# A change to a kernel

A Trainium2 kernel in raw Bass. Each change is traced through the code before it is run; then its result is given, and at the end why.

## The inputs

From the reference program:

~~~python
kernel_name = 'mk_xattn_ffn_d2_seqx_r8_992da3'
~~~

The reference program's inputs, by name, type and shape:

~~~text
x: float32 [128, 64, 128]
ctx_1024: float32 [128, 64, 128]
itok_BxS2_0_2047: int32 [128, 64]
mask_SxS2_bk1: bool [64, 64]
mask_BxS2_bf0: bool [128, 64]
L0_xattn_Wq: float32 [128, 128]
L0_xattn_bq: float32 [128]
L0_xattn_Wk: float32 [128, 128]
L0_xattn_bk: float32 [128]
L0_xattn_Wv: float32 [128, 128]
L0_xattn_bv: float32 [128]
L0_xattn_Wo: float32 [128, 128]
L0_xattn_bo: float32 [128]
L0_ffn_Wg: float32 [128, 8]
L0_ffn_W1: float32 [8, 128, 512]
L0_ffn_W2: float32 [8, 512, 128]
L1_xattn_Wq: float32 [128, 128]
L1_xattn_bq: float32 [128]
L1_xattn_Wk: float32 [128, 128]
L1_xattn_bk: float32 [128]
L1_xattn_Wv: float32 [128, 128]
L1_xattn_bv: float32 [128]
L1_xattn_Wo: float32 [128, 128]
L1_xattn_bo: float32 [128]
L1_ffn_W_fc: float32 [512, 128]
L1_ffn_W_proj: float32 [128, 512]
~~~

## The kernel

This version passes the check below. Parts that the changes do not touch are left out, as marked.

~~~python
from contextlib import ExitStack
import concourse.bass as bass
from concourse import mybir
ALU = mybir.AluOpType
ACT = mybir.ActivationFunctionType
AX = mybir.AxisListType
F32 = mybir.dt.float32
BF16 = mybir.dt.bfloat16
U8 = mybir.dt.uint8
U32 = mybir.dt.uint32
P = 128
BATCH, SEQ, DIM = 128, 64, 128
HEADS, HEAD = 16, 8
TOKENS = BATCH * SEQ
TILES = 4
CHUNK = TILES * P
CHUNKS = TOKENS // CHUNK
# ... lines 18 to 21 left out
EXPERTS, FF = 8, 512
FC = FF // P
SCALE = HEAD ** -0.5
EPS = 1e-5
MASKED = -3.0e38
TOP = 2
ROWS = 256
HALF_ROWS = ROWS // P
BLOCKS = (TOP * TOKENS + EXPERTS * (ROWS - 1)) // ROWS
REGION = TOKENS
# ... lines 32 to 37 stand in the diff
    with ctx:
        def sb(name, shape, dt=F32):
            return ctx.enter_context(nc.sbuf_tensor(name, shape, dt))
        def sem(name):
            return ctx.enter_context(nc.semaphore(name))
        bank = [ctx.enter_context(nc.psum_tensor(f"bank{i}", [P, 512], F32)) for i in range(8)]
        x = sb("x", [P, CHUNKS * TILES, DIM])
        ident = sb("ident", [P, P])
        identb = sb("identb", [P, P], BF16)
        head_mask = sb("head_mask", [P, HH])
        lower = sb("lower", [P, EXPERTS, EXPERTS])
        before = sb("before", [P, P])
        beforeb = sb("beforeb", [P, P], BF16)
        onesb = sb("onesb", [P, P], BF16)
        region = sb("region", [P, EXPERTS])
# ... lines 53 to 60 left out
        w_gate = sb("w_gate", [P, EXPERTS])
        w12 = sb("w12", [P, 2, EXPERTS, FF])
        w_fc = sb("w_fc", [P, FF])
        w_proj = sb("w_proj", [P, FC, DIM])
# ... lines 65 to 77 stand in the diff
        xT = sb("xT", [P, CHUNK])
        ctx_in = [sb(f"ctx_in{i}", [P, TILES, DIM]) for i in range(2)]
# ... lines 80 to 87 left out
        probsT = [sb(f"probsT{i}", [P, 4, P]) for i in range(2)]
# ... lines 89 to 94 stand in the diff
        rank = sb("rank", [P, TILES, EXPERTS])
        chosen = sb("chosen", [P, TOP, TILES, EXPERTS])
        selected = sb("selected", [P, TILES, EXPERTS], BF16)
        seen = sb("seen", [P, EXPERTS], BF16)
# ... lines 99 to 104 stand in the diff
        gexp = sb("gexp", [P, TILES, EXPERTS])
        top_exp = sb("top_exp", [P, TOP, TILES])
        row = sb("row", [P, TOP, TILES])
        to_row = sb("to_row", [P, TOP, TILES], U32)
        rows_to = sb("rows_to", [P, TOP, TILES], U32)
        row_of = sb("row_of", [P, CHUNKS, TOP * TILES])
# ... lines 111 to 113 left out
        weight_of = sb("weight_of", [P, CHUNKS, TOP * TILES])
        counts = sb("counts", [P, EXPERTS])
# ... lines 116 to 123 left out
        block_info = sb("block_info", [P, 3])
        block_row = sb("block_row", [1, P], U32)
        block_expert = sb("block_expert", [1, P], U32)
# ... lines 127 to 129 left out
        zeros = sb("zeros", [P, DIM])
# ... lines 131 to 146 left out
        by_expert = nc.dram_tensor("by_expert", (SCRATCH, DIM), F32).ap()
        results = nc.dram_tensor("results", (BLOCKS * ROWS, DIM), F32).ap()
        s_first = sem("s_first")
        s_const = sem("s_const")
        s_x = [sem(f"s_x{i}") for i in range(2)]
        s_out = [sem(f"s_out{i}") for i in range(2)]
        s_setup = sem("s_setup")
# ... lines 154 to 157 left out
        A = [dict() for _ in range(2)]
        for l in range(2):
            for name in ("ctx_in0", "ctx_in1", "ctx_turned", "x_turned", "k_made", "q_made", "v_made", "scores",
                         "turned", "pv", "o_turned", "wo", "ctx_evac", "x_evac", "k_evac", "k_ready", "q_ready",
# ... lines 162 to 169 stand in the diff
                                         "out")}
        block = ctx.enter_context(nc.Block())
        def tiles_of(t, c):
            return [t[:, bass.ds(c * TILES + j, 1), :].rearrange("p a d -> p (a d)") for j in range(TILES)]
# ... lines 174 to 180 stand in the diff
                sp.dma_start(dst, src, **how).then_inc(landed[0], 16)
            landed = [s_first]
            const(ident[:, :], d["ident"])
            const(head_mask[:, :], d["head_mask"])
            sp.dma_start(ctx_in[0][:, :, :], ctx_d[:, 0:TILES, :]).then_inc(A[0]["ctx_in0"], 16)
            sp.dma_start(x[:, 0:TILES, :], x_d[:, 0:TILES, :]).then_inc(s_x[0], 16)
# ... lines 187 to 216 left out
            with sp.Fori(0, CHUNKS // 2 - 1) as i:
                for p in range(2):
                    c = 2 * i + p
                    sp.wait_ge(s_x[p], 16 * (i + 1))
                    sp.dma_start(chunk_of(x, c + 2), chunk_of(x_d, c + 2)).then_inc(s_x[p], 16)
# ... lines 222 to 232 stand in the diff
                if turned is not None:
                    sp.wait_ge(E["turned"], turned)
# ... lines 235 to 257 left out
            for p in range(2):
                sp.wait_ge(s_out[p], 16 * (CHUNKS // 2))
        @block.vector
        def _(dve):
            dve.memset(q_masked[:, :, :, :], 0.0)
            for p in range(2):
# ... lines 264 to 270 stand in the diff
                    dve.memset(v_ext[p][64 * h2:64 * h2 + 64, :, :, h2 * (HEAD + 1) + HEAD], 1.0)
            dve.wait_ge(s_first, N_FIRST)
            dve.tensor_copy(identb[:, :], ident[:, :]).then_inc(s_setup, 1)
            def make_masks():
                dve.wait_ge(s_const, N_CONST)
# ... lines 276 to 283 left out
            def add_expert(c, slot, p, i):
                if slot == 0:
                    dve.wait_ge(E[f"gathered{p}"], 16 * TOP * TILES * (i + 1))
                for j, t in enumerate(tiles_of(x, c)):
                    k = slot * TILES + j
                    w = weight_of[:, bass.ds(c, 1), k:k + 1].rearrange("p a b -> p (a b)")
                    last = dve.scalar_tensor_tensor(out=t, in0=y_in[p][:, k, :], scalar=w, in1=t,
# ... lines 291 to 303 stand in the diff
                    dve.wait_ge(s["scores"], HALVES * c + u + 1)
# ... lines 305 to 310 left out
                def shift(u):
# ... lines 312 to 335 left out
                def residual(c, p):
                    dve.wait_ge(s["wo"], c + 1)
# ... lines 338 to 345 stand in the diff
                            invert_sums(c - 1, 3)
                        if u == 4:
                            invert_sums(c, 0)
                        if u == 6:
                            invert_sums(c, 1)
                        dve.drain()
                        mask_top(u)
                        shift(u)
                        if before is not None:
                            normalise()
                        if u == 2 and not first:
                            residual(c - 1, 1 - p)
                        if u == 0 and not last:
                            if l == 0:
                                dve.wait_ge(s_x[1 - p], 16 * i)
# ... lines 361 to 368 stand in the diff
                            mask_k(c + 1, 1 - p, (range(4, 6), range(6, 7), range(7, 8))[u - 3])
# ... lines 370 to 375 stand in the diff
                    dve.wait_ge(s_x[0], 16)
                take_stats(0)
# ... lines 378 to 482 stand in the diff
                              .broadcast_to([P, EXPERTS, n]), each(counts, n), ALU.is_lt)
            dve.tensor_tensor(tail[:, :, :], tail_rows[:, :, :], halves(counts), ALU.add)
# ... lines 485 to 496 left out
            dve.tensor_tensor(tail_to[:, :, :], tail[:, :, :], unused[:, :, :], ALU.add).then_inc(R["tails"], 1)
# ... lines 498 to 519 left out
            dve.tensor_scalar(block_info[:, 1:2], block_info[:, 1:2], 1.0 / REGION, None, ALU.mult)
            dve.drain()
# ... lines 522 to 529 stand in the diff
            for e in reversed(range(1, EXPERTS)):
                dve.tensor_scalar(moved_by[:, :, :], row_of[:, :, :], float(e * REGION), moved[:, e - 1:e],
# ... lines 532 to 535 left out
            dve.tensor_copy(result_row[:, :, :], row_of[:, :, :]).then_inc(R["result_rows"], 1)
# ... lines 537 to 622 left out
            finish(CHUNKS - 1, 1, CHUNKS // 2 - 1)
# ... lines 624 to 656 stand in the diff
                    gather(0, 0, True)
                    gather(1, 1, True)
# ... lines 659 to 685 stand in the diff
                    pool.indirect_dma_start(by_expert[:, :], bass.IndirectOffsetOnAxis(
                        ap=tail_to[:, k, e:e + 1], axis=0), zeros[:, :], None).then_inc(R["zeroed"], 16)
            def gather(c, p, first):
                if not first:
                    pool.wait_ge(E["added"], c - 1)
                rows = result_row[:, bass.ds(c, 1), :].rearrange("p a k -> p (a k)")
# ... lines 692 to 703 left out
# ... lines 704 to 715 stand in the diff
                s = A[l]
                def take_ctx(c):
                    act.wait_ge(s["ctx_turned"], c + 1)
                    copy(ctxT[:, :], bank[5][:, :]).then_inc(s["ctx_evac"], 1)
# ... lines 720 to 735 left out
                def take_x(c):
                    act.wait_ge(s["x_turned"], c + 1)
                    copy(xT[:, :], bank[5][:, :]).then_inc(s["x_evac"], 1)
# ... lines 739 to 759 left out
# ... lines 760 to 772 stand in the diff
                        norm(c + 1, s)
                    exponent(c, 3)
                    take_o(c, 0, 5)
                    if not last:
                        mask_k(c + 1, 1 - p, range(0, 2))
                    exponent(c, 4)
                    if not last:
                        take_x(c + 1)
                        mask_k(c + 1, 1 - p, range(2, 3))
                    exponent(c, 5)
                    if not last:
                        take_v(c + 1, 1 - p)
                    take_o(c, 1, 5)
                    if not last:
                        mask_k(c + 1, 1 - p, range(3, 4))
                    exponent(c, 6)
                    if not last:
# ... lines 790 to 795 stand in the diff
                mask_k(0, 0, range(HH // 2))
# ... lines 797 to 807 stand in the diff
                act.wait_ge(s["x_turned"], c + 1)
                copy(xT[:, :], bank[4][:, :]).then_inc(s["x_evac"], 1)
# ... lines 810 to 828 stand in the diff
# ... lines 829 to 892 left out
        def _(pe):
            pe.wait_ge(s_first, N_FIRST)
            pe.wait_ge(s_setup, 1)
            def turn(dst, src, done):
# ... lines 897 to 902 stand in the diff
# ... lines 903 to 961 left out
                def turn_o(c, j, b):
                    pe.wait_ge(s["o_norm"], TILES * c + j + 1)
                    pe.transpose(bank[b][:, 0:P], o_norm[:, :], ident[:, :]).then_inc(s["o_turned"], 1)
                def project_o(c, j, first=False):
                    if j == 0 and not first:
                        pe.wait_ge(s["residual"], c)
                    pe.wait_ge(s["o_evac"], TILES * c + j + 1)
# ... lines 969 to 975 stand in the diff
                            scores(c, p, u + 2)
                        if u == 0 and not first:
                            turn_o(c - 1, 3, 6)
                        if u == 1:
# ... lines 980 to 995 stand in the diff
                            weigh(c, p, 3)
                        if u == 5:
                            if not last:
                                make_v(c + 1)
                                pe.wait_ge(s["x_evac"], c + 2)
                            turn_o(c, 1, 5)
                            weigh(c, p, 4)
                        if u == 6:
                            project_o(c, 1)
                            if not last:
                                make_q(c + 1)
                            weigh(c, p, 5)
                        if u == 7:
                            if not last:
                                scores(c + 1, 1 - p, 0)
                                pe.wait_ge(s["v_ready"], c + 2)
                            turn_o(c, 2, 6)
                            weigh(c, p, 6)
                            if not last:
                                scores(c + 1, 1 - p, 1)
                            project_o(c, 2)
                            weigh(c, p, 7)
                pe.matmul(bank[7][:, 0:DIM], b_v[l][:, :].broadcast_to([P, P]), wo, start=True, stop=True)\
                  .then_inc(s["bias"], 1)
# ... lines 1020 to 1023 left out
# ... lines 1024 to 1070 stand in the diff
                pe.wait_ge(E[f"in{p}"], 16 * (i + 1))
# ... lines 1072 to 1190 left out
        "region": np.tile(np.arange(EXPERTS, dtype=np.float32) * REGION, (P, 1)),
# ... lines 1192 to 1205 left out
~~~

## The check

Each version is built for the chip and then run in the instruction-level simulator with its race detector on. The run must end, and the outputs must be finite and agree with the reference within bounds. A version can fail by a data race, a semaphore race, a deadlock, NaN or inf, wrong values, a read of memory that it has not written, or a refusal by the build. The simulator fills memory that was never written with NaN and refuses most reads of bytes that still belong to an earlier tile.

## Change 1, to the kernel above

~~~diff
--- before.py
+++ after.py
@@ -32,6 +32,8 @@
 SPARE = EXPERTS * REGION
 UNUSED = SPARE + ROWS
 SCRATCH = UNUSED + EXPERTS * ROWS
+RING = 4
+LOOPS = (CHUNKS - 4) // RING
 STEPS, BETA, THRESHOLD = 5, 0.9, 1.0
 def program(nc, d):
     ctx = ExitStack()
@@ -65,13 +67,13 @@
         pad_words = sb("pad_words", [P, CHUNKS * TILES, SEQ // 4], U32)
         attn_words = sb("attn_words", [P, SEQ // 4], U32)
         mask_add = sb("mask_add", [P, CHUNKS * TILES, SEQ], BF16)
-        stats = sb("stats", [P, TILES, 6])
-        meanvar = sb("meanvar", [P, TILES, 2])
+        stats = [sb(f"stats{i}", [P, TILES, 6]) for i in range(2)]
+        meanvar = [sb(f"meanvar{i}", [P, TILES, 2]) for i in range(2)]
         var = sb("var", [P, TILES])
         eps = sb("eps", [P, TILES])
-        shift = sb("shift", [P, TILES])
+        shift = [sb(f"shift{i}", [P, TILES]) for i in range(2)]
         power = sb("power", [P, TILES])
-        rstd = sb("rstd", [P, TILES])
+        rstd = [sb(f"rstd{i}", [P, TILES]) for i in range(2)]
         square = sb("square", [P, TILES])
         x_bias = [sb(f"x_bias{i}", [P, TILES, DIM]) for i in range(2)]
         xhat = sb("xhat", [P, TILES, DIM])
@@ -89,6 +91,8 @@
         rsum = sb("rsum", [P, HEADS])
         o_norm = sb("o_norm", [P, DIM])
         oT = sb("oT", [P, P])
+        routed = [sb(f"routed{i}", [P, TILES, DIM]) for i in range(RING)]
+        routedT = sb("routedT", [P, CHUNK])
         logits = sb("logits", [P, TILES, EXPERTS])
         above = sb("above", [P, TILES, EXPERTS, EXPERTS])
         equal = sb("equal", [P, TILES, EXPERTS, EXPERTS])
@@ -99,6 +103,7 @@
         tile_sum = sb("tile_sum", [P, EXPERTS])
         place = sb("place", [P, TILES, EXPERTS])
         picked = sb("picked", [P, TOP, TILES, EXPERTS])
+        picked_exp = sb("picked_exp", [P, TOP, TILES, EXPERTS])
         top = sb("top", [P, TILES])
         gsum = sb("gsum", [P, TILES])
         ssum = sb("ssum", [P, TILES])
@@ -162,8 +167,8 @@
                          "exp", "o_evac", "stats", "rstd", "xhat", "x_bias", "sub", "o_norm", "v_ready", "residual", "bias"):
                 A[l][name] = sem(f"s{l}_{name}")
         R = {n: sem(f"sr_{n}") for n in ("stats", "rstd", "xhat", "x_turned", "x_evac", "gate", "dist", "gexp",
-                                         "selected", "place", "rows", "scattered", "seen", "counts",
-                                         "tails", "zeroed", "info", "turned_info", "table", "result_rows")}
+                                         "logits", "selected", "place", "placed", "rows", "rows_taken", "scattered", "seen", "counts",
+                                         "tails", "zeroed", "spare", "info", "turned_info", "table", "result_rows")}
         E = {n: sem(f"se_{n}") for n in ("in0", "in1", "turned", "evac", "w1", "w2", "hidden", "relu", "y", "out",
                                          "stored0", "stored1", "gathered0", "gathered1", "added")}
         F = {n: sem(f"sf_{n}") for n in ("stats", "rstd", "xhat", "spikes", "count",  "x_turned", "x_evac", "hidden", "relu", "square", "y", "y_evac",
@@ -174,7 +179,7 @@
         def chunk_of(t, c):
             return t[:, bass.ds(c * TILES, TILES), :]
         N_FIRST = 16 * (2 + 4 + 4 + 1 + 1)
-        N_CONST = 16 * (4 + 4 + 1 + 1 + 4 + 12 + 1)
+        N_CONST = 16 * (4 + 4 + 1 + 1 + 4 + 12)
         @block.sync
         def _(sp):
             def const(dst, src, **how):
@@ -222,11 +227,12 @@
                     sp.wait_ge(A[0]["ctx_turned"], c + 1)
                     sp.dma_start(ctx_in[p][:, :, :], chunk_of(ctx_d, c + 2)).then_inc(A[0][f"ctx_in{p}"], 16)
             sp.wait_ge(s_setup, 1)
-            const(by_expert[SPARE:SPARE + ROWS, :].rearrange("(n p) d -> p n d", p=P),
-                  zeros[:, :].rearrange("p (a d) -> p a d", a=1).broadcast_to([P, HALF_ROWS, DIM]))
-            sp.wait_ge(s_const, N_CONST)
+            sp.dma_start(by_expert[SPARE:SPARE + ROWS, :].rearrange("(n p) d -> p n d", p=P),
+                  zeros[:, :].rearrange("p (a d) -> p a d", a=1).broadcast_to([P, HALF_ROWS, DIM]))\
+              .then_inc(R["spare"], 16)
             sp.wait_ge(R["scattered"], 16 * TOP * TILES * CHUNKS)
             sp.wait_ge(R["zeroed"], 16 * HALF_ROWS * EXPERTS)
+            sp.wait_ge(R["spare"], 16)
             sp.wait_ge(R["table"], 1)
             rows = [sp.alloc_register(f"load_row{i}") for i in range(2)]
             def load_block(p, r, turned):
@@ -264,7 +270,7 @@
                 dve.memset(v_ext[p][:, :, :, :], 0.0)
             dve.memset(zeros[:, :], 0.0)
             dve.memset(onesb[:, :], 1.0)
-            dve.memset(seen[:, :], 0.0)
+            dve.memset(seen[:, :], 0.0).then_inc(R["seen"], 1)
             dve.drain()
             for p in range(2):
                 for h2 in range(2):
@@ -291,13 +297,71 @@
                                                     op0=ALU.mult, op1=ALU.add)
                 if slot == TOP - 1:
                     last.then_inc(E["added"], 1)
-            def take_stats(c):
+            def take_stats(c, n=0):
                 for j, t in enumerate(tiles_of(x, c)):
-                    dve.bn_stats(stats[:, j, :], t)
-            def mean_var(done):
+                    dve.bn_stats(stats[n][:, j, :], t)
+            def mean_var(done, n=0):
                 for j in range(TILES):
-                    last = dve.bn_aggr(meanvar[:, j, :], stats[:, j, :])
+                    last = dve.bn_aggr(meanvar[n][:, j, :], stats[n][:, j, :])
                 last.then_inc(done, 1)
+            full = [P, TILES, EXPERTS, EXPERTS]
+            top_full = [P, TOP, TILES, EXPERTS]
+            def split(t):
+                return t.rearrange("p (a j) e -> p a j e", a=1).broadcast_to(top_full)
+            def choose(c):
+                dve.wait_ge(R["gate"], c + 1)
+                dve.tensor_copy(logits[:, :, :], bank[7][:, 0:TILES * EXPERTS].rearrange("p (j e) -> p j e", j=TILES))\
+                   .then_inc(R["logits"], 1)
+                yield
+                dve.tensor_reduce(top[:, :], logits[:, :, :], AX.X, ALU.max)
+                other = logits[:, :, :].rearrange("p j (a e) -> p j a e", a=1).broadcast_to(full)
+                own = logits[:, :, :].rearrange("p j (e a) -> p j e a", a=1).broadcast_to(full)
+                low = lower[:, :, :].rearrange("p (a e) f -> p a e f", a=1).broadcast_to(full)
+                dve.tensor_tensor(above[:, :, :, :], other, own, ALU.is_gt)
+                dve.tensor_tensor(equal[:, :, :, :], other, own, ALU.is_equal)
+                yield
+                t = top[:, :].rearrange("p (j a) -> p j a", a=1).broadcast_to([P, TILES, EXPERTS])
+                dve.tensor_tensor(gexp[:, :, :], logits[:, :, :], t, ALU.subtract).then_inc(R["dist"], 1)
+                dve.tensor_tensor(equal[:, :, :, :], equal[:, :, :, :], low, ALU.mult)
+                yield
+                dve.tensor_tensor(above[:, :, :, :], above[:, :, :, :], equal[:, :, :, :], ALU.add)
+                yield
+                dve.tensor_reduce(rank[:, :, :], above[:, :, :, :], AX.X, ALU.add)
+                yield
+                dve.tensor_scalar(selected[:, :, :], rank[:, :, :], TOP - 0.5, None, ALU.is_lt)\
+                   .then_inc(R["selected"], 1)
+                for k in range(TOP):
+                    dve.tensor_scalar(chosen[:, k, :, :], rank[:, :, :], float(k), None, ALU.is_equal)
+                yield
+            def find_rows(c):
+                first_row = region[:, :].rearrange("p (a e) -> p a e", a=1).broadcast_to([P, TILES, EXPERTS])
+                dve.wait_ge(R["place"], c + 1)
+                dve.tensor_tensor(place[:, :, :], bank[5][:, 0:TILES * EXPERTS].rearrange("p (j e) -> p j e", j=TILES),
+                                  first_row, ALU.add).then_inc(R["placed"], 1)
+                dve.tensor_reduce(tile_sum[:, :], selected[:, :, :].rearrange("p j e -> p e j"), AX.X, ALU.add)
+                dve.wait_ge(R["gexp"], c + 1)
+                dve.tensor_reduce(gsum[:, :], gexp[:, :, :], AX.X, ALU.add)
+                dve.tensor_tensor(picked_exp[:, :, :, :], chosen[:, :, :, :], split(gexp[:, :, :]), ALU.mult)
+                yield
+                dve.tensor_tensor(seen[:, :], seen[:, :], tile_sum[:, :], ALU.add).then_inc(R["seen"], 1)
+                dve.tensor_tensor(picked[:, :, :, :], chosen[:, :, :, :], split(place[:, :, :]), ALU.mult)
+                dve.tensor_reduce(top_exp[:, :, :], picked_exp[:, :, :, :], AX.X, ALU.add)
+                yield
+                dve.tensor_reduce(row[:, :, :], picked[:, :, :, :], AX.X, ALU.add)
+                dve.scalar_tensor_tensor(out=ssum[:, :], in0=gsum[:, :], scalar=1e-9, in1=top_exp[:, 0, :],
+                                         op0=ALU.mult, op1=ALU.add)
+                yield
+                dve.wait_ge(R["rows_taken"], c + 1)
+                dve.tensor_copy(to_row[:, :, :], row[:, :, :]).then_inc(R["rows"], 1)
+                dve.tensor_copy(row_of[:, bass.ds(c, 1), :], row[:, :, :].rearrange("p (a k) j -> p a (k j)", a=1))
+                dve.tensor_tensor(ssum[:, :], ssum[:, :], top_exp[:, 1, :], ALU.add)
+                yield
+                dve.reciprocal(ssum[:, :], ssum[:, :])
+                yield
+                r = ssum[:, :].rearrange("p (a j) -> p a j", a=1).broadcast_to([P, TOP, TILES])
+                w = weight_of[:, bass.ds(c, 1), :].rearrange("p a (k j) -> p (a k) j", k=TOP)
+                dve.tensor_tensor(w, top_exp[:, :, :], r, ALU.mult)
+                yield
             def attention(l):
                 s = A[l]
                 def top_score(c, u):
@@ -338,8 +402,12 @@
                     dve.wait_ge(s["x_bias"], c + 1)
                     dve.tensor_tensor(chunk_of(x, c), bank[7][:, :].rearrange("p (j d) -> p j d", j=TILES),
                                       x_bias[p][:, :, :], ALU.add).then_inc(s["residual"], 1)
-                def chunk(c, i, p, first, last, ahead):
+                def chunk(c, i, p, first, last, ahead, back):
                     top_score(c, 0)
+                    if l == 0 and back >= 3:
+                        finding = find_rows(c - 3)
+                    if l == 0 and back >= 2:
+                        choosing = choose(c - 2)
                     for u in range(HALVES):
                         before = (u - 4) // 2 if u in (4, 6) else 3 if u == 0 and not first else None
                         if u == 0 and not first:
@@ -361,8 +429,16 @@
                             take_stats(c + 1)
                         if u == 1 and not last:
                             mean_var(s["stats"])
+                        if l == 0 and back >= 3 and u < 6:
+                            next(finding)
+                        if l == 0 and back >= 1 and u == 3:
+                            take_stats(c - 1, 1)
+                        if l == 0 and back >= 1 and u == 4:
+                            mean_var(R["stats"], 1)
                         if u + 1 < HALVES:
                             top_score(c, u + 1)
+                        if l == 0 and back >= 2 and u >= 3 and u < 7:
+                            next(choosing)
                         if l == 1 and u in (5, 6) and ahead is not None:
                             add_expert(c + 2, u - 5, p, ahead)
                         if u in (3, 4, 5) and not last:
@@ -370,6 +446,10 @@
                     invert_sums(c, 2)
                     dve.drain()
                     normalise()
+                    if l == 0 and back >= 2:
+                        next(choosing)
+                        dve.drain()
+                        next(choosing)
                 dve.wait_ge(s["bias"], 1)
                 dve.tensor_tensor(b_o[l][:, :], b_o[l][:, :], bank[7][:, 0:DIM], ALU.add).then_inc(s["bias"], 1)
                 if l == 0:
@@ -378,105 +458,46 @@
                 dve.drain()
                 mean_var(s["stats"])
                 mask_k(0, 0, range(HH // 2, HH))
-                chunk(0, 1, 0, True, False, 1)
-                with dve.Fori(0, CHUNKS // 2 - 2) as i:
-                    for p in range(2):
-                        chunk(2 * i + 1 + p, i + 2, 1 - p, False, False, i + 1 + p)
-                chunk(CHUNKS - 3, CHUNKS // 2, 1, False, False, CHUNKS // 2 - 1)
-                chunk(CHUNKS - 2, CHUNKS // 2, 0, False, False, None)
-                chunk(CHUNKS - 1, 0, 1, False, True, None)
+                if l == 0:
+                    for c in range(3):
+                        if c == 2:
+                            dve.wait_ge(s_const, N_CONST)
+                            dve.tensor_copy(beforeb[:, :], before[:, :]).then_inc(s_setup, 1)
+                        chunk(c, (c + 1) // 2 + 1, c % 2, c == 0, False, None, c)
+                    with dve.Fori(0, LOOPS) as i:
+                        for q in range(RING):
+                            chunk(RING * i + 3 + q, 2 * i + 3 + q // 2, (3 + q) % 2, False, False, None, 3)
+                    chunk(CHUNKS - 1, 0, 1, False, True, None, 3)
+                else:
+                    chunk(0, 1, 0, True, False, 1, 0)
+                    with dve.Fori(0, CHUNKS // 2 - 2) as i:
+                        for p in range(2):
+                            chunk(2 * i + 1 + p, i + 2, 1 - p, False, False, i + 1 + p, 0)
+                    chunk(CHUNKS - 3, CHUNKS // 2, 1, False, False, CHUNKS // 2 - 1, 0)
+                    chunk(CHUNKS - 2, CHUNKS // 2, 0, False, False, None, 0)
+                    chunk(CHUNKS - 1, 0, 1, False, True, None, 0)
                 invert_sums(CHUNKS - 1, 3)
                 dve.drain()
                 normalise()
                 residual(CHUNKS - 1, 1)
                 dve.drain()
             attention(0)
-            full = [P, TILES, EXPERTS, EXPERTS]
-            top_full = [P, TOP, TILES, EXPERTS]
-            def split(t):
-                return t.rearrange("p (a j) e -> p a j e", a=1).broadcast_to(top_full)
-            def choose(c):
-                dve.wait_ge(R["gate"], c + 1)
-                dve.tensor_copy(logits[:, :, :], bank[5][:, 0:TILES * EXPERTS].rearrange("p (j e) -> p j e", j=TILES))
-                dve.drain()
-                dve.tensor_reduce(top[:, :], logits[:, :, :], AX.X, ALU.max)
-                other = logits[:, :, :].rearrange("p j (a e) -> p j a e", a=1).broadcast_to(full)
-                own = logits[:, :, :].rearrange("p j (e a) -> p j e a", a=1).broadcast_to(full)
-                low = lower[:, :, :].rearrange("p (a e) f -> p a e f", a=1).broadcast_to(full)
-                dve.tensor_tensor(above[:, :, :, :], other, own, ALU.is_gt)
-                dve.tensor_tensor(equal[:, :, :, :], other, own, ALU.is_equal)
-                dve.drain()
-                t = top[:, :].rearrange("p (j a) -> p j a", a=1).broadcast_to([P, TILES, EXPERTS])
-                dve.tensor_tensor(gexp[:, :, :], logits[:, :, :], t, ALU.subtract).then_inc(R["dist"], 1)
-                dve.tensor_tensor(equal[:, :, :, :], equal[:, :, :, :], low, ALU.mult)
-                dve.drain()
-                dve.tensor_tensor(above[:, :, :, :], above[:, :, :, :], equal[:, :, :, :], ALU.add)
-                dve.drain()
-                dve.tensor_reduce(rank[:, :, :], above[:, :, :, :], AX.X, ALU.add)
-                dve.drain()
-                dve.tensor_scalar(selected[:, :, :], rank[:, :, :], TOP - 0.5, None, ALU.is_lt)\
-                   .then_inc(R["selected"], 1)
-                for k in range(TOP):
-                    dve.tensor_scalar(chosen[:, k, :, :], rank[:, :, :], float(k), None, ALU.is_equal)
-            def weights(c):
-                dve.drain()
-                dve.wait_ge(R["gexp"], c + 1)
-                dve.tensor_reduce(gsum[:, :], gexp[:, :, :], AX.X, ALU.add)
-                dve.tensor_tensor(picked[:, :, :, :], chosen[:, :, :, :], split(gexp[:, :, :]), ALU.mult)
-                dve.drain()
-                dve.tensor_reduce(top_exp[:, :, :], picked[:, :, :, :], AX.X, ALU.add)
-                dve.drain()
-                dve.scalar_tensor_tensor(out=ssum[:, :], in0=gsum[:, :], scalar=1e-9, in1=top_exp[:, 0, :],
-                                         op0=ALU.mult, op1=ALU.add)
-                dve.drain()
-                dve.tensor_tensor(ssum[:, :], ssum[:, :], top_exp[:, 1, :], ALU.add)
-                dve.drain()
-                dve.reciprocal(ssum[:, :], ssum[:, :])
-                dve.drain()
-                r = ssum[:, :].rearrange("p (a j) -> p a j", a=1).broadcast_to([P, TOP, TILES])
-                w = weight_of[:, bass.ds(c, 1), :].rearrange("p a (k j) -> p (a k) j", k=TOP)
-                dve.tensor_tensor(w, top_exp[:, :, :], r, ALU.mult)
-            def find_rows(c):
-                dve.wait_ge(R["place"], c + 1)
-                dve.tensor_reduce(tile_sum[:, :], selected[:, :, :].rearrange("p j e -> p e j"), AX.X, ALU.add)
-                first_row = region[:, :].rearrange("p (a e) -> p a e", a=1).broadcast_to([P, TILES, EXPERTS])
-                dve.tensor_tensor(place[:, :, :], bank[6][:, 0:TILES * EXPERTS].rearrange("p (j e) -> p j e", j=TILES),
-                                  first_row, ALU.add)
-                dve.drain()
-                dve.tensor_tensor(seen[:, :], seen[:, :], tile_sum[:, :], ALU.add).then_inc(R["seen"], 1)
-                dve.tensor_tensor(picked[:, :, :, :], chosen[:, :, :, :], split(place[:, :, :]), ALU.mult)
-                dve.drain()
-                dve.tensor_reduce(row[:, :, :], picked[:, :, :, :], AX.X, ALU.add)
-                dve.drain()
-            def put_rows(c):
-                dve.tensor_copy(to_row[:, :, :], row[:, :, :]).then_inc(R["rows"], 1)
-                dve.tensor_copy(row_of[:, bass.ds(c, 1), :], row[:, :, :].rearrange("p (a k) j -> p a (k j)", a=1))
-            def route(c, last, first=False):
-                choose(c)
-                if not last:
-                    take_stats(c + 1)
+            dve.drain()
+            take_stats(CHUNKS - 1, 1)
+            dve.drain()
+            mean_var(R["stats"], 1)
+            for c in range(CHUNKS - 3, CHUNKS):
+                for step in find_rows(c):
                     dve.drain()
-                    mean_var(R["stats"])
-                weights(c)
-                find_rows(c)
-                if not first:
-                    dve.wait_ge(R["scattered"], 16 * TOP * TILES * c)
-                put_rows(c)
-            dve.wait_ge(s_const, N_CONST)
-            take_stats(0)
-            dve.tensor_copy(beforeb[:, :], before[:, :]).then_inc(s_setup, 1)
-            dve.drain()
-            mean_var(R["stats"])
-            route(0, False, True)
-            with dve.Fori(1, CHUNKS - 1) as c:
-                route(c, False)
-            route(CHUNKS - 1, True)
+                if c < CHUNKS - 1:
+                    for step in choose(c + 1):
+                        dve.drain()
             def each(t, n):
                 return t[:, :].rearrange("p (e a) -> p e a", a=1).broadcast_to([P, EXPERTS, n])
             def halves(t):
                 return t[:, :].rearrange("p (a e) -> p a e", a=1).broadcast_to([P, HALF_ROWS, EXPERTS])
             dve.wait_ge(R["counts"], 1)
-            dve.tensor_copy(counts[:, :], bank[6][:, 0:EXPERTS])
+            dve.tensor_copy(counts[:, :], bank[5][:, 0:EXPERTS])
             dve.drain()
             n = REGION // ROWS
             dve.tensor_tensor(started[:, :, :], starts[:, :].rearrange("p (a n) -> p a n", a=1)
@@ -522,8 +543,8 @@
             dve.tensor_tensor(block_info[:, 0:1], block_info[:, 0:1], block_info[:, 2:3], ALU.add)\
                .then_inc(R["info"], 1)
             dve.wait_ge(R["turned_info"], 1)
-            dve.tensor_copy(block_row[:, :], bank[6][0:1, 0:P]).then_inc(R["table"], 1)
-            dve.tensor_copy(block_expert[:, :], bank[6][0:1, P:2 * P]).then_inc(R["table"], 1)
+            dve.tensor_copy(block_row[:, :], bank[5][0:1, 0:P]).then_inc(R["table"], 1)
+            dve.tensor_copy(block_expert[:, :], bank[5][0:1, P:2 * P]).then_inc(R["table"], 1)
             dve.drain()
             dve.tensor_scalar(moved[:, :], nblocks[:, :], -float(ROWS), float(REGION), ALU.mult, ALU.add)
             dve.drain()
@@ -624,33 +645,50 @@
         @block.gpsimd
         def _(pool):
             pool.memset(power[:, :], -0.5)
-            pool.memset(eps[:, :], EPS)
+            pool.memset(eps[:, :], EPS).then_inc(R["rows_taken"], 1)
             pool.drain()
-            def layer_norm(c, s):
+            def layer_norm(c, s, n=0):
                 pool.wait_ge(s["stats"], c + 1)
-                pool.tensor_tensor(var[:, :], meanvar[:, :, 1], eps[:, :], ALU.add)
+                pool.tensor_tensor(var[:, :], meanvar[n][:, :, 1], eps[:, :], ALU.add)
                 pool.drain()
-                pool.tensor_tensor(rstd[:, :], var[:, :], power[:, :], ALU.pow)
+                pool.tensor_tensor(rstd[n][:, :], var[:, :], power[:, :], ALU.pow)
                 pool.drain()
-                pool.tensor_tensor(square[:, :], rstd[:, :], rstd[:, :], ALU.mult)
+                pool.tensor_tensor(square[:, :], rstd[n][:, :], rstd[n][:, :], ALU.mult)
                 pool.drain()
                 pool.tensor_tensor(square[:, :], square[:, :], var[:, :], ALU.mult)
                 pool.drain()
                 pool.tensor_scalar(square[:, :], square[:, :], -0.5, 1.5, ALU.mult, ALU.add)
                 pool.drain()
-                pool.tensor_tensor(rstd[:, :], rstd[:, :], square[:, :], ALU.mult)
+                pool.tensor_tensor(rstd[n][:, :], rstd[n][:, :], square[:, :], ALU.mult)
                 pool.drain()
-                pool.tensor_tensor(square[:, :], meanvar[:, :, 0], rstd[:, :], ALU.mult)
+                pool.tensor_tensor(square[:, :], meanvar[n][:, :, 0], rstd[n][:, :], ALU.mult)
                 pool.drain()
-                pool.tensor_scalar(shift[:, :], square[:, :], -1.0, None, ALU.mult).then_inc(s["rstd"], 1)
+                pool.tensor_scalar(shift[n][:, :], square[:, :], -1.0, None, ALU.mult).then_inc(s["rstd"], 1)
+            def scatter(c, q):
+                pool.wait_ge(R["rows"], c + 1)
+                pool.tensor_tensor(rows_to[:, :, :], to_row[:, :, :],
+                                   zeros[:, 0:TOP * TILES].bitcast(U32).rearrange("p (k j) -> p k j", k=TOP), ALU.add)\
+                    .then_inc(R["rows_taken"], 1)
+                pool.drain()
+                for k in range(TOP):
+                    for j in range(TILES):
+                        pool.indirect_dma_start(by_expert[:, :], bass.IndirectOffsetOnAxis(
+                            ap=rows_to[:, k, j:j + 1], axis=0), routed[q][:, j, :], None).then_inc(R["scattered"], 16)
+                pool.wait_ge(R["scattered"], 16 * TOP * TILES * (c + 1))
             def attention(l):
                 s = A[l]
-                def chunk(c, p, first, ahead):
+                def chunk(c, p, first, ahead, q=None):
                     layer_norm(c, s)
                     if not first:
                         pool.wait_ge(s["residual"], c - 1)
                     bo = b_o[l][:, :].rearrange("p (a d) -> p a d", a=1).broadcast_to([P, TILES, DIM])
                     pool.tensor_tensor(x_bias[p][:, :, :], chunk_of(x, c), bo, ALU.add).then_inc(s["x_bias"], 1)
+                    if l == 0 and q is None and c >= 2 or q is not None:
+                        if q is not None or c > 2:
+                            pool.wait_ge(R["xhat"], c - 2)
+                        layer_norm(c - 2, R, 1)
+                    if q is not None:
+                        scatter(c - RING, q)
                     if l == 1 and ahead:
                         gather(c + 2, p, False)
                 if l == 1:
@@ -659,27 +697,26 @@
                 pool.wait_ge(s["bias"], 2)
                 for p in range(2):
                     chunk(p, p, True, True)
+                if l == 0:
+                    for c in range(2, RING):
+                        chunk(c, c % 2, False, False)
+                    with pool.Fori(1, CHUNKS // RING) as i:
+                        for q in range(RING):
+                            chunk(RING * i + q, q % 2, False, False, q)
+                    return
                 with pool.Fori(1, CHUNKS // 2 - 1) as i:
                     for p in range(2):
                         chunk(2 * i + p, p, False, True)
                 for p in range(2):
                     chunk(CHUNKS - 2 + p, p, False, False)
             attention(0)
-            pool.wait_ge(s_const, N_CONST)
-            def scatter(c):
-                pool.wait_ge(R["rows"], c + 1)
-                pool.tensor_tensor(rows_to[:, :, :], to_row[:, :, :],
-                                   zeros[:, 0:TOP * TILES].bitcast(U32).rearrange("p (k j) -> p k j", k=TOP), ALU.add)
-                pool.drain()
-                for k in range(TOP):
-                    for j in range(TILES):
-                        pool.indirect_dma_start(by_expert[:, :], bass.IndirectOffsetOnAxis(
-                            ap=rows_to[:, k, j:j + 1], axis=0), xhat[:, j, :], None).then_inc(R["scattered"], 16)
-            layer_norm(0, R)
-            with pool.Fori(0, CHUNKS - 1) as c:
-                layer_norm(c + 1, R)
-                scatter(c)
-            scatter(CHUNKS - 1)
+            pool.wait_ge(R["xhat"], CHUNKS - 2)
+            layer_norm(CHUNKS - 2, R, 1)
+            scatter(CHUNKS - 4, (CHUNKS - 4) % RING)
+            pool.wait_ge(R["xhat"], CHUNKS - 1)
+            layer_norm(CHUNKS - 1, R, 1)
+            for c in range(CHUNKS - 3, CHUNKS):
+                scatter(c, c % RING)
             pool.wait_ge(R["tails"], 1)
             for k in range(HALF_ROWS):
                 for e in range(EXPERTS):
@@ -704,12 +741,22 @@
         def _(act):
             def copy(dst, src):
                 return act.activation(dst, src, ACT.Copy)
-            def norm(c, s):
-                act.wait_ge(s["rstd"], c + 1)
-                for j, t in enumerate(tiles_of(x, c)):
-                    last = act.activation(xhat[:, j, :], t, ACT.Identity, scale=rstd[:, j:j + 1],
-                                          bias=shift[:, j:j + 1])
-                last.then_inc(s["xhat"], 1)
+            def norm(c, s, n=0, dst=None, tiles=range(TILES)):
+                if tiles[0] == 0:
+                    act.wait_ge(s_first, N_FIRST)
+                    act.wait_ge(s["rstd"], c + 1)
+                t = tiles_of(x, c)
+                for j in tiles:
+                    last = act.activation((xhat if dst is None else dst)[:, j, :], t[j], ACT.Identity,
+                                          scale=rstd[n][:, j:j + 1], bias=shift[n][:, j:j + 1])
+                if tiles[-1] == TILES - 1:
+                    last.then_inc(s["xhat"], 1)
+            def take_routed(c):
+                act.wait_ge(R["x_turned"], c + 1)
+                copy(routedT[:, :], bank[6][:, :]).then_inc(R["x_evac"], 1)
+            def gate_exp(c):
+                act.wait_ge(R["dist"], c + 1)
+                act.activation(gexp[:, :, :], gexp[:, :, :], ACT.Exp).then_inc(R["gexp"], 1)
             act.wait_ge(s_first, N_FIRST)
             act.wait_ge(s_setup, 1)
             def attention(l):
@@ -760,13 +807,17 @@
                 def take_o(c, j, b):
                     act.wait_ge(s["o_turned"], TILES * c + j + 1)
                     copy(oT[:, :], bank[b][:, 0:P]).then_inc(s["o_evac"], 1)
-                def chunk(c, p, first, last):
+                def chunk(c, p, first, last, back=0, q=None):
                     exponent(c, 0)
                     if not first:
                         take_o(c - 1, 3, 6)
+                    if back >= 2:
+                        norm(c - 2, R, 1, routed[(q - 2) % RING], range(2, TILES))
                     exponent(c, 1)
                     if not last:
                         take_ctx(c + 1)
+                    if back >= 2:
+                        take_routed(c - 2)
                     exponent(c, 2)
                     if not last:
                         take_k(c + 1)
@@ -790,6 +841,10 @@
                         take_q(c + 1)
                     exponent(c, 7)
                     take_o(c, 2, 6)
+                    if back >= 2:
+                        gate_exp(c - 2)
+                    if back >= 1:
+                        norm(c - 1, R, 1, routed[(q - 1) % RING], range(0, 2))
                 norm(0, s)
                 take_ctx(0)
                 take_k(0)
@@ -797,11 +852,19 @@
                 take_x(0)
                 take_q(0)
                 take_v(0, 0)
-                chunk(0, 0, True, False)
-                with act.Fori(0, CHUNKS // 2 - 1) as i:
-                    for p in range(2):
-                        chunk(2 * i + 1 + p, 1 - p, False, False)
-                chunk(CHUNKS - 1, 1, False, True)
+                if l == 0:
+                    for c in range(3):
+                        chunk(c, c % 2, c == 0, False, c, c % RING)
+                    with act.Fori(0, LOOPS) as i:
+                        for q in range(RING):
+                            chunk(RING * i + 3 + q, (3 + q) % 2, False, False, 3, (3 + q) % RING)
+                    chunk(CHUNKS - 1, 1, False, True, 3, (CHUNKS - 1) % RING)
+                else:
+                    chunk(0, 0, True, False)
+                    with act.Fori(0, CHUNKS // 2 - 1) as i:
+                        for p in range(2):
+                            chunk(2 * i + 1 + p, 1 - p, False, False)
+                    chunk(CHUNKS - 1, 1, False, True)
                 take_o(CHUNKS - 1, 3, 6)
             attention(0)
             def take_x(c, s):
@@ -810,19 +873,12 @@
             def relu(dst, n, s, slot):
                 act.wait_ge(s["hidden"], n + 1)
                 act.activation(dst, bank[slot][:, :], ACT.Relu).then_inc(s["relu"], 1)
-            def route(c, last):
-                act.wait_ge(R["dist"], c + 1)
-                act.activation(gexp[:, :, :], gexp[:, :, :], ACT.Exp).then_inc(R["gexp"], 1)
-                if not last:
-                    act.wait_ge(R["scattered"], 16 * TOP * TILES * (c + 1))
-                    norm(c + 1, R)
-                    take_x(c + 1, R)
-            act.wait_ge(s_const, N_CONST)
-            norm(0, R)
-            take_x(0, R)
-            with act.Fori(0, CHUNKS - 1) as c:
-                route(c, False)
-            route(CHUNKS - 1, True)
+            norm(CHUNKS - 2, R, 1, routed[(CHUNKS - 2) % RING], range(2, TILES))
+            take_routed(CHUNKS - 2)
+            norm(CHUNKS - 1, R, 1, routed[(CHUNKS - 1) % RING])
+            gate_exp(CHUNKS - 2)
+            take_routed(CHUNKS - 1)
+            gate_exp(CHUNKS - 1)
             def take_hidden(b, p, first):
                 if not first:
                     act.wait_ge(E["y"], b - 1)
@@ -897,6 +953,27 @@
                 for j in range(TILES):
                     last = pe.transpose(dst[:, j * P:(j + 1) * P], src[:, j, :], ident[:, :])
                 last.then_inc(done, 1)
+            def turn_routed(c, q, x_chunks):
+                pe.wait_ge(R["xhat"], c + 1)
+                pe.wait_ge(A[0]["o_evac"], TILES * x_chunks)
+                turn(bank[6], routed[q], R["x_turned"])
+            def gate(c, chunks):
+                pe.wait_ge(A[0]["residual"], chunks)
+                pe.wait_ge(R["x_evac"], c + 1)
+                for j in range(TILES):
+                    last = pe.matmul(bank[7][:, j * EXPERTS:(j + 1) * EXPERTS], routedT[:, j * P:(j + 1) * P],
+                                     w_gate[:, :], start=True, stop=True)
+                last.then_inc(R["gate"], 1)
+            def count_before(c):
+                pe.wait_ge(R["seen"], c + 1)
+                pe.wait_ge(R["selected"], c + 1)
+                out = bank[5][:, 0:TILES * EXPERTS].rearrange("p (j e) -> p j e", j=TILES)
+                pe.matmul(out, beforeb[:, :], selected[:, :, :], start=True, stop=False)
+                for j in range(TILES - 1):
+                    pe.matmul(out[:, j + 1:TILES, :], onesb[:, :],
+                              selected[:, j:j + 1, :].broadcast_to([P, TILES - 1 - j, EXPERTS]), start=False, stop=False)
+                pe.matmul(out, onesb[:, :], seen[:, :].rearrange("p (a e) -> p a e", a=1)
+                          .broadcast_to([P, TILES, EXPERTS]), start=False, stop=True).then_inc(R["place"], 1)
             def attention(l):
                 s = A[l]
                 wq, wk, wv, wo = (w_attn[l][:, i, :] for i in range(4))
@@ -969,7 +1046,10 @@
                     ins = pe.matmul(bank[7][:, j * P:(j + 1) * P], oT[:, :], wo, start=True, stop=True)
                     if j == TILES - 1:
                         ins.then_inc(s["wo"], 1)
-                def chunk(c, i, p, first, last):
+                def chunk(c, i, p, first, last, back=0, q=None):
+                    if back >= 3:
+                        pe.wait_ge(s["q_ready"], c + 1)
+                        count_before(c - 3)
                     for u in range(HALVES):
                         turn_scores(c, u)
                         if u < HALVES - 2:
@@ -980,16 +1060,26 @@
                             weigh(c, p, 0)
                             if not first:
                                 project_o(c - 1, 3)
+                            if back >= 3:
+                                pe.wait_ge(R["placed"], c - 2)
                             if not last:
                                 turn_ctx(c + 1, i, 1 - p)
+                            if back >= 2:
+                                turn_routed(c - 2, (q - 2) % RING, c)
                         if u == 2:
+                            if back >= 2:
+                                pe.wait_ge(R["x_evac"], c - 1)
                             if not last:
                                 make_k(c + 1)
                             weigh(c, p, 1)
                         if u == 3:
+                            if back >= 2:
+                                gate(c - 2, c)
                             turn_o(c, 0, 5)
                             weigh(c, p, 2)
                         if u == 4:
+                            if back >= 2:
+                                pe.wait_ge(R["logits"], c - 1)
                             project_o(c, 0, first)
                             if not last:
                                 turn_x(c + 1)
@@ -1024,47 +1114,36 @@
                 make_v(0)
                 scores(0, 0, 0)
                 scores(0, 0, 1)
-                chunk(0, 0, 0, True, False)
-                with pe.Fori(0, CHUNKS // 2 - 1) as i:
-                    for p in range(2):
-                        chunk(2 * i + 1 + p, i + 1, 1 - p, False, False)
-                chunk(CHUNKS - 1, 0, 1, False, True)
+                if l == 0:
+                    for c in range(3):
+                        if c == 2:
+                            pe.wait_ge(s_const, N_CONST)
+                            pe.wait_ge(s_setup, 2)
+                        chunk(c, (c + 1) // 2, c % 2, c == 0, False, c, c % RING)
+                    with pe.Fori(0, LOOPS) as i:
+                        for q in range(RING):
+                            chunk(RING * i + 3 + q, 2 * i + 2 + q // 2, (3 + q) % 2, False, False, 3, (3 + q) % RING)
+                    chunk(CHUNKS - 1, 0, 1, False, True, 3, (CHUNKS - 1) % RING)
+                else:
+                    chunk(0, 0, 0, True, False)
+                    with pe.Fori(0, CHUNKS // 2 - 1) as i:
+                        for p in range(2):
+                            chunk(2 * i + 1 + p, i + 1, 1 - p, False, False)
+                    chunk(CHUNKS - 1, 0, 1, False, True)
                 turn_o(CHUNKS - 1, 3, 6)
                 project_o(CHUNKS - 1, 3)
             attention(0)
-            def gate(c):
-                pe.wait_ge(R["x_evac"], c + 1)
-                for j in range(TILES):
-                    last = pe.matmul(bank[5][:, j * EXPERTS:(j + 1) * EXPERTS], xT[:, j * P:(j + 1) * P],
-                                     w_gate[:, :], start=True, stop=True)
-                last.then_inc(R["gate"], 1)
-            def count_before(c, first):
-                if not first:
-                    pe.wait_ge(R["seen"], c)
-                pe.wait_ge(R["selected"], c + 1)
-                out = bank[6][:, 0:TILES * EXPERTS].rearrange("p (j e) -> p j e", j=TILES)
-                pe.matmul(out, beforeb[:, :], selected[:, :, :], start=True, stop=False)
-                for j in range(TILES - 1):
-                    pe.matmul(out[:, j + 1:TILES, :], onesb[:, :],
-                              selected[:, j:j + 1, :].broadcast_to([P, TILES - 1 - j, EXPERTS]), start=False, stop=False)
-                pe.matmul(out, onesb[:, :], seen[:, :].rearrange("p (a e) -> p a e", a=1)
-                          .broadcast_to([P, TILES, EXPERTS]), start=False, stop=True).then_inc(R["place"], 1)
-            pe.wait_ge(s_const, N_CONST)
-            pe.wait_ge(s_setup, 2)
-            pe.wait_ge(R["xhat"], 1)
-            turn(bank[4], xhat, R["x_turned"])
-            gate(0)
-            count_before(0, True)
-            with pe.Fori(1, CHUNKS) as c:
-                pe.wait_ge(R["xhat"], c + 1)
-                turn(bank[4], xhat, R["x_turned"])
-                gate(c)
-                count_before(c, False)
-            pe.wait_ge(R["seen"], CHUNKS)
-            pe.matmul(bank[6][:, 0:EXPERTS], onesb[:, :], seen[:, :], start=True, stop=True).then_inc(R["counts"], 1)
+            count_before(CHUNKS - 3)
+            for c in range(CHUNKS - 2, CHUNKS):
+                turn_routed(c, c % RING, CHUNKS)
+                gate(c, CHUNKS)
+                count_before(c)
+            pe.wait_ge(R["seen"], CHUNKS + 1)
+            pe.wait_ge(R["placed"], CHUNKS)
+            pe.matmul(bank[5][:, 0:EXPERTS], onesb[:, :], seen[:, :], start=True, stop=True).then_inc(R["counts"], 1)
             pe.wait_ge(R["info"], 1)
             for k in range(2):
-                last = pe.transpose(bank[6][0:1, k * P:(k + 1) * P], block_info[:, k:k + 1], ident[:, :])
+                last = pe.transpose(bank[5][0:1, k * P:(k + 1) * P], block_info[:, k:k + 1], ident[:, :])
             last.then_inc(R["turned_info"], 1)
             pe.wait_ge(R["table"], 2)
             def turn_block(b, p, i, first):
~~~

### Trace

1. Hunks in order.
   - `RING = 4` and `LOOPS = (16-4)//4 = 3` are added.
   - `stats`, `meanvar`, `shift`, `rstd` become pairs. `routed[4]`, `routedT`, `picked_exp` are new.
   - Semaphores `logits`, `placed`, `rows_taken`, `spare` are new in `R`.
   - `N_CONST` drops by 16. The spare-row DMA moves to `R["spare"]`.
   - Vector: `choose` and `find_rows` become generators inside `chunk`; chunks 0-2, a loop over 3-14, then 15, then a tail.
   - Pool: `layer_norm(..., R, 1)` and `scatter` move inside `chunk`.
   - ACT: the routing norm is split over two chunks; `take_routed` reads bank 6.
   - PE: `turn_routed` uses bank 6, `gate` bank 7, `count_before` bank 5. Counts and the block table move from bank 6 to bank 5.

2. Indices. Vector's old second argument was `i + 2` for chunks 2i+1 and 2i+2. The new one gives 1, 2, 2 for chunks 0-2. In the loop, chunk 3 gets 3, chunk 4 gets 3, chunk 5 gets 4, chunk 14 gets 4+3+1 = 8, which was `CHUNKS // 2`. PE: 0, 1, 1, then chunk 3 gets 2 and chunk 14 gets 4+2+1 = 7, the old `i+1` at i = 6. Parity `(3 + q) % 2` matches, and 3 + 4·3 = 15 leaves the last chunk.

3. Generators. `find_rows` has six yields and six `next` calls, u = 0..5. `choose` has six: u = 3..6 plus two at the end. Each u has a `dve.drain()`, and the last two calls have a drain between them. `above` is summed at u=6; u=7 drains; `rank` reads it after that. The next chunk's u=0 drain precedes the read of `selected` and `chosen`. `gexp` is read at u=0 and rewritten at u=5. Every same-engine dependency has a drain, which the Trainium skill says is needed, since a plain Vector read-after-write is not safe.

4. Is `N_CONST` reached by chunk 2? The removed term matches the removed `const` call. The spare DMA used to follow the load loop, so the old total could not have been awaited there. The remaining constant loads are in left-out lines; the printed count stays consistent. `s_setup` reaches 2 when Vector copies `beforeb` before its chunk 2, and PE waits for 2.

5. Removed `s_const` waits on SP, ACT and Pool. ACT's later work follows PE through `R["x_turned"]`. Pool reads `zeros` in `scatter` after `R["rows"]`, an increment by Vector, which wrote them. SP waits `s_setup` before the spare DMA and `R["spare"]` before loading blocks.

6. Can the spare DMA race with the scatters, no longer ordered before them? The spare rows are SPARE..SPARE+255; scattered rows are below EXPERTS·REGION = SPARE. Tail zeros go into tails or from UNUSED on. The bytes are disjoint, and eight indirect DMAs to `by_expert[:, :]` already fly together, so whole-tensor overlap is evidently not the measure among those. Some uncertainty stays.

7. Bank 5. At chunk c, `count_before(c-3)` waits `q_ready >= c+1`, which follows the bank's earlier evacuations: `take_o(c-1,1,5)` was awaited by `project_o`. `make_q`'s bank is not printed. Vector reads at u=0 and increments `placed`; PE waits `placed >= c-2` before `turn_ctx`. For c=3 this is 1, from `find_rows(0)`. `seen >= c-2`: at c=3 the memset gives 1; at c=4 one update makes 2.

8. Bank 6. `turn_routed` waits `o_evac >= 4c`, so `take_o(c-1,3,6)` has finished; PE waits `R["x_evac"] >= c-1` before `make_k`. Bank 7: `gate` waits `residual >= c`; `project_o(c,0)` is preceded by `logits >= c-1`. Each gate matmul has `start=True` and does not accumulate, so clearing flags harms no data.

9. Does the single `meanvar[1]` get overwritten early? Vector writes chunk c-1's at u=4 of chunk c; Pool reads chunk c-2's in its chunk c. At u=2 Vector's `residual(c-1)` waits `wo`, needing ACT's `take_o(c-1,3,6)` in chunk c. ACT got there after `norm(c-2)` at the end of chunk c-1, which waited `R["rstd"]`. Pool had read it. At the tail, `residual(15)` needs `take_o(15,3,6)`, issued after `norm(14)`: the same chain.

10. `rstd[1]`: Pool waits `R["xhat"] >= c-2`, both halves of chunk c-3, before overwriting. At c=2 nothing precedes; c=3 waits 1. Ring: ACT writes chunk c-1 into slot `(q-1)%4`, formerly chunk c-5. Its `rstd` comes from Pool chunk c+1, after the closing wait of `scatter(c-5)` in chunk c-1. PE's read of that slot was closed by `x_turned`.

11. Cross waits. Vector chunk c, u=3, waits `rows_taken >= c-2`, which is the memset plus scatters 0..c-4. Pool chunk c supplies the last: it needs stats c+1, residual c-1, R stats c-1 and rows c-3, all from Vector chunk c-1, and xhat c-2 from ACT chunk c-1. ACT's end of chunk c-1 needs only the norm that comes before the scatter. Vector u=3 waits the gate, which PE issues before `turn_o(c,0,5)`, so PE does not first need Vector's u=4. No cycle.

12. Tail. `count_before(13)` needs seen 14 (1+13) and selected 14, from chunk 15. Pool runs norm 14, scatter 12, waits xhat 15, norm 15, then scatters 13-15. `find_rows(13)` needs `rows_taken` 14: scatters 0..12 plus one. `find_rows(14)` needs 15, after scatter 13, which needs rows 14, already given. ACT's `norm(15)` needs R stats 16, which Vector issues first. `gate(15)` overwrites logits 14 in bank 7; `count_before(14)` waited `selected` 15, after that copy. Final `seen` is 17, `placed` 16, both as awaited.

13. Space. Growth is 8192 for `routed`, 2048 for `routedT`, 256 for `picked_exp` and about 160 for the pairs, some 10.4 KiB; the total cannot be formed. The routing operands keep their engines: Pool touches no PSUM. The only bank change for Vector is the bank index.

14. Weighing. No missing wait or cycle appears. The riskiest new access is `meanvar[1]` at u=4, closed by `dve.wait_ge(s["wo"], c + 1)` through ACT's `norm`. Next are the unordered spare DMA, closed by disjoint rows, and SBUF space. A pass is forecast.

Verdict before the run: it passes the check (chance of passing: 77 in 100).

### Result

The version passed the check.

## Why change 1 passed

A near version failed with a data race:

~~~text
RaceCondition: Single-core race (core 0)
WRITE(rstd1) without proper synchronization with prior op READ(rstd1) which is Activation instruction #567, but this WRITE is only synchronized with Activation instructions through #566.
Prior Instruction I-4686 : ACT Activation out=[dt.float32@routed2_set+256:[[512, 128], [1, 128]]] in=[dt.float32@x_set+7424:[[8192, 128], [1, 128]], dt.float32@shift1_set+2:[[4, 128], [1, 1]], dt.float32@rstd1_set+2:[[4, 128], [1, 1]], 0] func=ActivationFunctionType.Identity 
Current Instruction I-3417 :  PL TensorTensor out=[dt.float32@rstd1_set:[[4, 128], [1, 4]]] in=[dt.float32@var_set:[[4, 128], [1, 4]], dt.float32@power_set:[[4, 128], [1, 4]]] op=AluOpType.pow 
~~~

From that version to this one:

~~~diff
--- before.py
+++ after.py
@@ -169,5 +169,5 @@
         R = {n: sem(f"sr_{n}") for n in ("stats", "rstd", "xhat", "x_turned", "x_evac", "gate", "dist", "gexp",
                                          "logits", "selected", "place", "placed", "rows", "rows_taken", "scattered", "seen", "counts",
-                                         "tails", "zeroed", "info", "turned_info", "table", "result_rows")}
+                                         "tails", "zeroed", "spare", "info", "turned_info", "table", "result_rows")}
         E = {n: sem(f"se_{n}") for n in ("in0", "in1", "turned", "evac", "w1", "w2", "hidden", "relu", "y", "out",
                                          "stored0", "stored1", "gathered0", "gathered1", "added")}
@@ -230,7 +230,8 @@
             sp.dma_start(by_expert[SPARE:SPARE + ROWS, :].rearrange("(n p) d -> p n d", p=P),
                   zeros[:, :].rearrange("p (a d) -> p a d", a=1).broadcast_to([P, HALF_ROWS, DIM]))\
-              .then_inc(R["zeroed"], 16)
+              .then_inc(R["spare"], 16)
             sp.wait_ge(R["scattered"], 16 * TOP * TILES * CHUNKS)
-            sp.wait_ge(R["zeroed"], 16 * (HALF_ROWS * EXPERTS + 1))
+            sp.wait_ge(R["zeroed"], 16 * HALF_ROWS * EXPERTS)
+            sp.wait_ge(R["spare"], 16)
             sp.wait_ge(R["table"], 1)
             rows = [sp.alloc_register(f"load_row{i}") for i in range(2)]
@@ -684,4 +685,6 @@
                     pool.tensor_tensor(x_bias[p][:, :, :], chunk_of(x, c), bo, ALU.add).then_inc(s["x_bias"], 1)
                     if l == 0 and q is None and c >= 2 or q is not None:
+                        if q is not None or c > 2:
+                            pool.wait_ge(R["xhat"], c - 2)
                         layer_norm(c - 2, R, 1)
                     if q is not None:
@@ -708,6 +711,8 @@
                     chunk(CHUNKS - 2 + p, p, False, False)
             attention(0)
+            pool.wait_ge(R["xhat"], CHUNKS - 2)
             layer_norm(CHUNKS - 2, R, 1)
             scatter(CHUNKS - 4, (CHUNKS - 4) % RING)
+            pool.wait_ge(R["xhat"], CHUNKS - 1)
             layer_norm(CHUNKS - 1, R, 1)
             for c in range(CHUNKS - 3, CHUNKS):
~~~

The easiest place to break is the tail of the routing pipeline, where Pool's `layer_norm(CHUNKS - 1, R, 1)` overwrites the single `rstd[1]`. ACT reads it for chunk 14 in two halves: tiles 0-1 at the end of chunk 15, tiles 2-3 only after `take_o(CHUNKS - 1, 3, 6)`. `pool.wait_ge(R["xhat"], CHUNKS - 1)` keeps it right: 15 increments mean that both halves of norms 0 to 14 are done.

The near version lacked it. Its message fits exactly: `x_set+7424` is 58·128, chunk 14 tile 2, written to `routed2`. Pool waited only on `R["stats"]` 16. Vector gives that after `residual(CHUNKS - 1, 1)`, which reaches back to `take_o(CHUNKS - 1, 3, 6)`, likely #566, one instruction before the named read.

Inside the loop the order holds even without the new wait: Vector increments `R["stats"]` for c-2 at u=4 of chunk c-1, after `choose(c - 3)` at u=3 has waited for the gate, which follows that chunk's norm. In the tail, `take_stats(CHUNKS - 1, 1)` comes before `choose(14)`, so that chain is missing. The rule is from the overview skill page, engines synchronise only through semaphores; the message applies it to this pair.

On a chip. No chip run of this version is shown, and a pass in the simulator leaves that open.

The trace in hindsight. The forecast was right. Step 10 came nearest: it asked about overwriting `rstd[1]`, but closed it with the `R["xhat"]` wait inside Pool's chunks, where the order holds even without it; step 12 listed the tail wait ("waits xhat 15, norm 15") without saying what it protects. Step 9 is false in "issued after `norm(14)`": only tiles 0-1 precede `take_o(15,3,6)`, tiles 2-3 follow it. That is enough for `meanvar[1]`, but the other half is the read that raced. Step 14 ranked `meanvar[1]` riskiest; the run points to `rstd[1]` in the tail. Steps 4 and 7 rested partly on left-out lines (constant loads, the bank of `make_q`). Step 3 overstates its source: the skill's VectorE page calls a Vector read-after-write with nothing in between unsafe, but the remedies it names are a semaphore, an intervening Vector op or strict ordering, not a drain. The pass settles the space doubt of step 13 and, for the simulator, the overlap doubt of step 6.

To carry over. When a stage is software-pipelined across engines, check each single-buffered operand again in the epilogue: an order that the loop gets indirectly from another wait can vanish there, and half of a split reader may come after the event relied on.
